# A change to a kernel

A Trainium2 kernel in raw Bass. Each change is traced through the code before it is run; then its result is given, and at the end why.

## The inputs

From the reference program:

~~~python
kernel_name = 'mk_conv_seq_d2_conv_nchw1024_07f928'
~~~

The reference program's inputs, by name, type and shape:

~~~text
x: float32 [2, 1024, 32, 32]
L0_conv_log_A: float32 [32]
L0_conv_w_dt: float32 [32]
L0_conv_b_dt: float32 []
L0_conv_g_ssm: float32 [32, 32]
L0_conv_b_ssm: float32 [32, 32]
L0_conv_g_ffn: float32 [32, 32]
L0_conv_b_ffn: float32 [32, 32]
L0_conv_W1: float32 [1024, 4096]
L0_conv_bb1: float32 [4096]
L0_conv_W2: float32 [4096, 1024]
L0_conv_bb2: float32 [1024]
L1_conv_Wt: float32 [512, 1024]
L1_conv_Wp: float32 [512, 1024]
L1_conv_Wg: float32 [512, 1024]
L1_conv_Wz: float32 [1024, 512]
L1_conv_gn_w: float32 [1024]
L1_conv_gn_b: float32 [1024]
~~~

## The kernel

This version passes the check below. Parts that the changes do not touch are left out, as marked.

~~~python
import math
import concourse.bass as bass
from concourse import mybir
F32 = mybir.dt.float32
F32R = mybir.dt.float32r
ACT = mybir.ActivationFunctionType
ALU = mybir.AluOpType
AX_X = mybir.AxisListType.X
P = 128
HALF = 512
B, S, ED, HID, CP = 2, 1024, 1024, 4096, 512
D = 32
ST, KT = S // P, ED // P
JB = 4
ROUNDS = HID // P // JB
OT = CP // P
RPT = P // D
LN_EPS = 1e-5
GAMMA = 1e-4
ALPHA2 = [(2.0 * GAMMA) ** k / math.factorial(k) * math.exp(-2.0 * GAMMA) for k in range(3)]
W1_SLABS = HID // P
SLABS = 2 * W1_SLABS + 4 * OT
TILES_FF = 2 * W1_SLABS
TILES_GP = TILES_FF + 4 * OT
# ... lines 25 to 32 stand in the diff
    K = 1024
    start = -(-nc.sbuf_base // 64) * 64
    def at(name, offset, shape, dt=F32):
        return nc.alloc_sbuf_tensor_at(name, shape, dt, offset=start + offset)
    acc = at("acc", 0, [P, ST, ED])
    act_hi = at("act_hi", 32 * K, [P, KT, S], F32R)
    act_lo = at("act_lo", 64 * K, [P, KT, S], F32R)
    xe = at("xe", 32 * K, [P, ST, ED])
# ... lines 41 to 44 left out
    xn = at("xn", 96 * K, [P, ST, ED])
# ... lines 46 to 50 left out
    zsb = at("zsb", 128 * K, [P, ST, ED])
# ... lines 52 to 54 left out
    part = at("part", 184 * K, [P, 4, HALF])
    dec = at("dec", 184 * K, [P, 2, S // 4])
    decay = at("decay", 186 * K, [P, S])
    bb2_b = at("bb2_b", 192 * K, [P, ED])
    spread_s = at("spread_s", 196 * K, [P, KT, P])
    o = 200 * K
    const_s = at("const_s", o, [P, P + KT * D]); o += 4 * (P + KT * D)
    ones = at("ones", o, [P, P]); o += 4 * P
    dtw = at("dtw", o, [P, KT, D]); o += 4 * KT * D
    col = at("col", o, [P, COLS]); o += 4 * COLS
    wcol = at("wcol", o, [P, 8]); o += 32
    drow = at("drow", o, [P, 8]); o += 32
    st6 = at("st6", o, [P, ST, 2, 6]); o += 48 * ST
    zst = at("zst", o, [P, 2 * ST, 6]); o += 24 * 2 * ST
# ... lines 69 to 74 stand in the diff
    psum1 = at("psum1", o, [P, 2, OT]); o += 8 * OT
    s3 = at("s3", o, [P, 8]); o += 32
    alpha2 = at("alpha2", o, [P, 8]); o += 32
    coef = at("coef", o, [P, 8]); o += 32
    zmv = at("zmv", o, [P, 8]); o += 32
    zw = at("zw", o, [P, 8]); o += 32
# ... lines 81 to 83 left out
    ident = const_s[:, 0:P]
    mask = const_s[:, P:P + KT * D].rearrange("p (k r) -> p k r", k=KT)
    A = nc.alloc_psum_tensor("A", [P, 4, HALF], F32)
    C = nc.alloc_psum_tensor("C", [P, 4, HALF], F32)
    def pair(t, i):
        return t[:, 2 * (i % 2):2 * (i % 2) + 2, :]
    def flat(ap):
# ... lines 91 to 97 stand in the diff
              "x1_hi", "x1_split", "g_ready", "pg_ready", "p_used", "s3_ready", "tot_done", "coef_ready",
              "t_lin", "t_used", "y_parts", "y_split", "z_ready", "z_stats", "zmv_ready", "mu_done", "mu_ready",
              "zw_ready", "var_done", "zve_ready", "zrstd_ready", "zscale_ready", "zbias_ready", "zn_ready",
              "add_dve", "add_pool", "dve_c", "alpha_ready", "b1_ready"):
        sem[n] = nc.alloc_semaphore(n)
    x_in = [nc.alloc_semaphore(f"x_in{i}") for i in range(ST)]
    slab_in = [sem["slab_in0"], sem["slab_in1"]]
    def slab_pos(g, j):
        return 8 * g + (0, 1, 4, 6)[j]
    W2_POS = (2, 3, 5, 7)
    def load_slab(sp, b, pos, slot, src):
        if not (isinstance(pos, int) and pos + SLABS * b < 2):
            sp.wait_ge(sem["w_ready"], pos + SLABS * b - 1)
# ... lines 111 to 134 stand in the diff
                    load_slab(sp, b, p0, 0, w2[JB * g])
                    load_slab(sp, b, p0 + 1, 1, w2[JB * g + 1])
                    load_slab(sp, b, p0 + 2, 0, slabs[JB * g + 2])
                    load_slab(sp, b, p0 + 3, 1, w2[JB * g + 2])
                    load_slab(sp, b, p0 + 4, 0, slabs[JB * g + 3])
                    load_slab(sp, b, p0 + 5, 1, w2[JB * g + 3])
                    load_slab(sp, b, p0 + 6, 0, slabs[JB * g + 4])
                    load_slab(sp, b, p0 + 7, 1, slabs[JB * g + 5])
                for m in range(W1_SLABS + 2, W1_SLABS + 4 * OT):
                    load_slab(sp, b, m + W1_SLABS, m % 2, slabs[m])
                    if b + 1 < B and m == W1_SLABS + 4 * OT - 2:
                        sp.wait_ge(sem["tileA"], TILES * b + TILES_T)
                        load_x(b + 1, xe, x_in)
                if b + 1 < B:
                    load_slab(sp, b + 1, 0, 0, slabs[0])
                    load_slab(sp, b + 1, 1, 1, slabs[1])
                    sp.wait_ge(sem["tileA"], TILES * (b + 1))
                    load_x(b + 1, xr, [sem["xr_in"]])
                for c in range(ST):
                    name, v = added(b, c)
# ... lines 155 to 160 stand in the diff
            pool.memset(mhalf[:], -0.5).then_inc(sem["ones_ready"], 1)
            def low(b, pos, slot, hi, lo):
                pool.wait_ge(sem["w_hi_ready"], SLABS * b + pos + 1)
                nc.gpsimd.tensor_tensor(lo, raw[:, slot, :], hi.bitcast(F32), ALU.subtract).then_inc(sem["w_ready"], 1)
            def low1(b, pos, ring):
# ... lines 166 to 178 stand in the diff
                for c in range(ST):
                    if added(b, c)[0] == "add_pool":
# ... lines 181 to 199 stand in the diff
                    low(b, 8 * g + 3, 1, w2_hi[:, 1, :], w2_lo[:, 1, :])
                    low(b, 8 * g + 4, 0, w1_hi[:, 0, :], w1_lo[:, 0, :])
                    low(b, 8 * g + 5, 1, w2_hi[:, 2, :], w2_lo[:, 2, :])
                    low(b, 8 * g + 6, 0, w1_hi[:, 1, :], w1_lo[:, 1, :])
                    low(b, 8 * g + 7, 1, w2_hi[:, 3, :], w2_lo[:, 3, :])
                    low(b, 8 * g + 8, 0, w1_hi[:, 0, :], w1_lo[:, 0, :])
                    low(b, 8 * g + 9, 1, w1_hi[:, 1, :], w1_lo[:, 1, :])
# ... lines 207 to 212 stand in the diff
                    low1(b + 1, 1, 1)
            z_out(B - 1)
        @block.scalar
        def _(act):
            def high(b, pos, loads, slot, dst, free):
                act.wait_ge(slab_in[slot], 16 * loads)
                if free:
                    act.wait_ge(sem[free[0]], free[1])
                nc.scalar.activation(dst, raw[:, slot, :], ACT.Copy).then_inc(sem["w_hi_ready"], 1)
            def high1(b, m):
                pos = m if m < 2 else m + W1_SLABS
                last = m - 2 if m >= 2 else m + W1_SLABS + 4 * OT - 2
                done = 2 * (last + 1) if last < W1_SLABS + 3 * OT else TILES_T + 4 * (last - W1_SLABS - 3 * OT + 1)
# ... lines 226 to 232 stand in the diff
                    .then_inc(sem["xnT_ready"], 1)
            def z_norm(b):
                act.wait_ge(sem["zbias_ready"], b + 1)
# ... lines 236 to 241 stand in the diff
            nc.scalar.activation(drow[:, 3:4], drow[:, 1:2], ACT.Copy, scale=-1.0).then_inc(sem["negA_ready"], 1)
            act.wait_ge(sem["negA_ready"], 1)
            act.wait_ge(sem["ones_ready"], 2)
            for h in range(2 * KT):
                transposed(0, h)
            high1(0, 0)
            high1(0, 1)
            for b in range(B):
                act.wait_ge(sem["abs_ready"], b + 1)
                nc.scalar.activation(dec[:, 0, :], dec[:, 0, :], ACT.Exp).then_inc(sem["exp_ready"], 1)
                act.wait_ge(sem["exp_ready"], b + 1)
                nc.scalar.activation(dec[:, 0, :], dec[:, 0, :], ACT.Ln, bias=ones[:, 0:1]).then_inc(sem["log_ready"], 1)
                act.wait_ge(sem["sp_ready"], b + 1)
                act.wait_ge(sem["decay_zero"], b + 1)
                for j in range(4):
                    q = slice(j * D, (j + 1) * D)
                    nc.scalar.activation(decay[q, j * S // 4:(j + 1) * S // 4], dec[q, 1, :], ACT.Exp, scale=drow[q, 3:4])\
# ... lines 259 to 274 stand in the diff
                        u = TILES_FF * b + 8 * g + i
                        act.wait_ge(sem["tileA"], TILES * b + 8 * g + i + 1)
                        if not isinstance(u, int) or u >= 4:
                            act.wait_ge(sem["hid_split"], u - 3)
                        nc.scalar.activation(part[:, i % 4, :], A[:, i % 4, :], ACT.Gelu, bias=b1g[:, j:j + 1])
                        nc.scalar.activation(hid_hi[:, j, n * HALF:(n + 1) * HALF], A[:, i % 4, :], ACT.Gelu,
                                             bias=b1g[:, j:j + 1]).then_inc(sem["gelu_parts"], 1)
                def ff_round(g):
                    n0 = SLABS // 2 * b + 4 * g + 2
                    u0 = TILES * b + 8 * g
                    last = ("tileC", ROWS_Y * b + ST * g + 1)
                    high(b, 8 * g + 2, n0, 0, w2_hi[:, 0, :], last)
                    high(b, 8 * g + 3, n0, 1, w2_hi[:, 1, :], None)
                    act.wait_ge(sem["b1_ready"], ROUNDS * b + g + 1)
                    gelus(g, 0)
                    high(b, 8 * g + 4, n0 + 1, 0, w1_hi[:, 0, :], ("tileA", u0 + 2))
                    high(b, 8 * g + 5, n0 + 1, 1, w2_hi[:, 2, :], None)
                    gelus(g, 1)
                    high(b, 8 * g + 6, n0 + 2, 0, w1_hi[:, 1, :], ("tileA", u0 + 4))
                    high(b, 8 * g + 7, n0 + 2, 1, w2_hi[:, 3, :], None)
                    gelus(g, 2)
                    gelus(g, 3)
                    high(b, 8 * g + 8, n0 + 3, 0, w1_hi[:, 0, :], ("tileA", u0 + 6))
                    high(b, 8 * g + 9, n0 + 3, 1, w1_hi[:, 1, :], ("tileA", u0 + 8))
# ... lines 299 to 302 left out
                for st in range(ST):
                    act.wait_ge(sem["yadded"], ST * ROUNDS * (b + 1) - ST + st + 1)
                    nc.scalar.activation(act_hi[:, st, :], acc[:, st, :], ACT.Copy).then_inc(sem["x1_hi"], 1)
                act.wait_ge(sem["tileC"], ROWS_Y * (b + 1))
                for o in range(OT):
                    for n in range(2):
                        act.wait_ge(sem["tileA"], TILES * b + TILES_FF + 4 * o + n + 1)
                        nc.scalar.activation(gsb[:, o, n * HALF:(n + 1) * HALF], A[:, n, :], ACT.Copy,
                                             accum_out=gsum[:, 2 * o + n:2 * o + n + 1]).then_inc(sem["g_ready"], 1)
                    high1(b, W1_SLABS + 2 * o + 2)
                    high1(b, W1_SLABS + 2 * o + 3)
                for i in range(2 * OT):
                    act.wait_ge(sem["t_used"], 2 * OT * b + i + 1)
                    nc.scalar.activation(part[:, i % 4, :], part[:, i % 4, :], ACT.Identity, bias=coef[:, 0:1])\
                        .then_inc(sem["y_parts"], 1)
                    act.wait_ge(sem["y_parts"], 2 * (2 * OT * b + i) + 1)
                    nc.scalar.activation(hid_hi[:, i // 2, (i % 2) * HALF:(i % 2 + 1) * HALF], part[:, i % 4, :],
                                         ACT.Copy).then_inc(sem["y_parts"], 1)
                    if i % 2:
                        high1(b, W1_SLABS + 2 * OT + 2 + i // 2)
                for i in range(2 * ST):
                    act.wait_ge(sem["tileA"], TILES * b + TILES_T + i + 1)
                    nc.scalar.activation(zsb[:, i // 2, (i % 2) * HALF:(i % 2 + 1) * HALF], A[:, i % 4, :], ACT.Copy)\
                        .then_inc(sem["z_ready"], 1)
                    if b + 1 < B and i >= TR_AT:
                        transposed(b + 1, 2 * (i - TR_AT))
# ... lines 329 to 339 stand in the diff
            chain = [0]
            def link(ins):
                chain[0] += 1
                ins.then_inc(sem["dve_c"], 1)
# ... lines 344 to 351 stand in the diff
                nc.vector.tensor_scalar(dst[:, st, :], src[:, st, :], mv[:, st, 0:1], rstd[:, st:st + 1],
                                        ALU.subtract, ALU.mult).then_inc(sem["norm_ready"], 1)
            def split_part(i, name, v, dst):
                dve.wait_ge(sem[name], v)
                return nc.vector.tensor_tensor(dst[0], part[:, i % 4, :], dst[1].bitcast(F32), ALU.subtract)
            def minus_abs(b):
                dve.wait_ge(sem["dt_done"], b + 1)
                V = C[:, 3, 0:S // 4]
                nc.vector.tensor_scalar(dec[:, 0, :], V, drow[:, 2:3], 0.0, ALU.add, ALU.min)
                nc.vector.tensor_scalar(dec[:, 1, :], V, drow[:, 2:3], 0.0, ALU.add, ALU.max).then_inc(sem["relu_ready"], 1)
                dve.wait_ge(sem["relu_ready"], b + 1)
                nc.vector.tensor_tensor(dec[:, 0, :], dec[:, 0, :], dec[:, 1, :], ALU.subtract).then_inc(sem["abs_ready"], 1)
            def tile_stats(n, st, src):
                for h in range(2):
                    i = nc.vector.bn_stats(st6[:, st, h, :], src[:, st, h * HALF:(h + 1) * HALF])
                i.then_inc(sem["rows_ready"], 1)
            def tile_mv(n, st):
                dve.wait_ge(sem["rows_ready"], n + st + 1)
                nc.vector.bn_aggr(mv[:, st, :], st6[:, st, :, :].rearrange("p a c -> p (a c)")).then_inc(sem["stats"], 1)
            def x_stats(b, st):
                dve.wait_ge(x_in[st], 16 * (b + 1))
# ... lines 373 to 388 stand in the diff
                    nc.vector.tensor_tensor(acc[:, :, c], flat(pair(C, k)).rearrange("p (s c) -> p s c", s=ST),
                                            xr[:, :, c], ALU.add).then_inc(sem["radd_done"], 1)
                lag = 2 if b else 1
                for k in range(KT + lag):
                    if k < KT:
# ... lines 394 to 424 stand in the diff
                        cut = (slice(None), i // 2, slice((i % 2) * HALF, (i % 2 + 1) * HALF))
                        split_part(i, "gelu_parts", TILES_FF * b + 8 * g + i + 1, (hid_lo[cut], hid_hi[cut]))\
                            .then_inc(sem["hid_split"], 1)
                def round_bias(g):
                    nc.vector.tensor_scalar(b1g[:, 0:JB], col[:, bass.ds(C_B1 + JB * g, JB)], 0.0, None, ALU.add)\
                        .then_inc(sem["b1_ready"], 1)
                round_bias(0)
                def add_y(g, st):
                    dve.wait_ge(sem["tileC"], ROWS_Y * b + ST * g + st + 2)
                    nc.vector.tensor_tensor(acc[:, st, :], flat(pair(C, st)), acc[:, st, :], ALU.add)\
                        .then_inc(sem["yadded"], 1)
                def x1_part(st):
                    dve.wait_ge(sem["x1_hi"], ST * b + st + 1)
                    nc.vector.tensor_tensor(act_lo[:, st, :], acc[:, st, :], act_hi[:, st, :].bitcast(F32), ALU.subtract)\
# ... lines 439 to 451 left out
                for o in range(OT):
                    dve.wait_ge(sem["g_ready"], 2 * OT * b + 2 * o + 2)
                    dve.wait_ge(sem["tileA"], TILES * b + TILES_FF + 4 * o + 4)
                    pp = flat(A[:, 2:4, :])
                    nc.vector.tensor_tensor_reduce(out=pg[:, o % 2, :], in0=pp, in1=gsb[:, o, :], scale=1.0, scalar=0.0,
                                                   op0=ALU.mult, op1=ALU.add, accum_out=psum1[:, 0, o:o + 1])\
# ... lines 458 to 461 left out
                    nc.vector.tensor_tensor_reduce(out=ppg[:], in0=pp, in1=pg[:, o % 2, :], scale=1.0, scalar=0.0,
                                                   op0=ALU.mult, op1=ALU.add, accum_out=psum1[:, 1, o:o + 1])\
# ... lines 464 to 468 left out
                nc.vector.tensor_tensor(coef[:, 0:3], C[:, 0, 0:3], alpha2[:, 0:3], ALU.mult).then_inc(sem["coef_ready"], 1)
                dve.wait_ge(sem["coef_ready"], b + 1)
                for i in range(2 * OT + 1):
                    if i < 2 * OT:
                        dve.wait_ge(sem["tileA"], TILES * b + TILES_GP + i + 1)
                        if i >= 4:
                            dve.wait_ge(sem["y_split"], 2 * OT * b + i - 3)
                        nc.vector.tensor_scalar(part[:, i % 4, :], A[:, i % 4, :], coef[:, 2:3], coef[:, 1:2],
                                                ALU.mult, ALU.add).then_inc(sem["t_lin"], 1)
                        dve.wait_ge(sem["t_lin"], 2 * OT * b + i + 1)
                        nc.vector.tensor_tensor(part[:, i % 4, :], A[:, i % 4, :], part[:, i % 4, :], ALU.mult)\
                            .then_inc(sem["t_used"], 1)
                    if i:
                        h = i - 1
                        cut = (slice(None), h // 2, slice((h % 2) * HALF, (h % 2 + 1) * HALF))
                        split_part(h, "y_parts", 2 * (2 * OT * b + i), (hid_lo[cut], hid_hi[cut])).then_inc(sem["y_split"], 1)
                for i in range(2 * ST):
                    dve.wait_ge(sem["z_ready"], 2 * ST * b + i + 1)
                    nc.vector.bn_stats(zst[:, i, :], zsb[:, i // 2, (i % 2) * HALF:(i % 2 + 1) * HALF])\
                        .then_inc(sem["z_stats"], 1)
                    if b + 1 < B:
                        n1 = 2 * ST * (b + 1)
                        if 1 <= i <= 4:
                            x_stats(b + 1, 2 * i - 2)
                            x_stats(b + 1, 2 * i - 1)
                        if i == 4:
# ... lines 495 to 500 stand in the diff
                dve.wait_ge(sem["mu_done"], b + 1)
                link(nc.vector.tensor_scalar(zmv[:, 2:3], A[:, 3, 0:1], 1.0 / P, None, ALU.mult))
                link(nc.vector.tensor_tensor(zmv[:, 3:4], zmv[:, 0:1], zmv[:, 2:3], ALU.subtract))
# ... lines 504 to 510 stand in the diff
                dve.wait_ge(sem["zrstd_ready"], b + 1)
                nc.vector.tensor_scalar(zscale[:], col[:, C_GN:C_GN + ST], zw[:, 3:4], None, ALU.mult)\
                    .then_inc(sem["zscale_ready"], 1)
# ... lines 514 to 523 stand in the diff
                nc.tensor.matmul(dst, hi, rhs_hi, start=first, stop=False)
                nc.tensor.matmul(dst, hi, rhs_lo, start=False, stop=False)
                return nc.tensor.matmul(dst, lo, rhs_hi, start=False, stop=last)
            def slab_tile(bank, ring, n, off=0, kn=KT, width=P, src=(act_hi, act_lo)):
                for k in range(kn):
                    c = slice(k * width + off, k * width + off + P)
                    r = slice(n * HALF, (n + 1) * HALF)
                    last = three(A[:, bank, :], w1_hi[:, ring, c], w1_lo[:, ring, c], src[0][:, k, r], src[1][:, k, r],
# ... lines 532 to 562 stand in the diff
                    pe.wait_ge(sem["zve_ready"], b)
                for k in range(KT + 1):
                    if k < KT:
                        if k >= 2:
                            pe.wait_ge(sem["scanned"], KT * b + k - 1)
                        for n in range(2):
                            i = nc.tensor.matmul(pair(A, k)[:, n, :], spread_s[:, k, :], decay[:, n * HALF:(n + 1) * HALF],
                                                 start=True, stop=True)
                        i.then_inc(sem["bc_done"], 1)
                    if k:
                        pe.wait_ge(sem["scanned"], KT * b + k)
                        if k >= 3:
                            pe.wait_ge(sem["radd_done"], KT * b + k - 2)
                        dst = flat(pair(C, k - 1))
# ... lines 577 to 596 stand in the diff
                        for n in range(2):
# ... lines 598 to 606 stand in the diff
                            pe.wait_ge(sem["yadded"], v - 1)
                        for j in range(JB):
                            if st == 0:
                                pe.wait_ge(sem["w_ready"], SLABS * b + 8 * g + W2_POS[j] + 1)
                                pe.wait_ge(sem["hid_split"], TILES_FF * b + 8 * g + 2 * j + 2)
                            s = slice(st * P, (st + 1) * P)
                            for n in range(2):
                                r = slice(n * HALF, (n + 1) * HALF)
                                ins = three(pair(C, st)[:, n, :], hid_hi[:, j, s], hid_lo[:, j, s], w2_hi[:, j, r],
                                            w2_lo[:, j, r], j == 0, j == JB - 1)
                        ins.then_inc(sem["tileC"], 1)
# ... lines 618 to 620 left out
                def gp_tiles(o):
                    for w in range(2):
                        pe.wait_ge(sem["w_ready"], SLABS * b + 2 * W1_SLABS + 2 * o + w + 1)
                        if isinstance(o, int):
                            pe.wait_ge(sem["gelu_parts"], TILES_FF * (b + 1))
                        elif w == 0:
# ... lines 627 to 629 left out
                        for n in range(2):
                            for k in range(KT):
                                if isinstance(o, int) and w == 0 and n == 0:
                                    pe.wait_ge(sem["x1_split"], ST * b + k + 1)
                                c = slice(k * P, (k + 1) * P)
                                r = slice(n * HALF, (n + 1) * HALF)
                                ins = three(A[:, 2 * w + n, :], w1_hi[:, w, c], w1_lo[:, w, c], act_hi[:, k, r],
                                            act_lo[:, k, r], k == 0, k == KT - 1)
                            ins.then_inc(sem["tileA"], 1)
# ... lines 639 to 649 left out
                nc.tensor.matmul(C[:, 0, 0:3], ones[:], s3[:, 0:3], start=True, stop=True).then_inc(sem["tot_done"], 1)
# ... lines 651 to 656 left out
                for i in range(2 * ST):
# ... lines 658 to 662 left out
                    for k in range(OT):
                        if i < 2:
                            pe.wait_ge(sem["y_split"], 2 * OT * b + 2 * k + n + 1)
                        c = slice(k * 2 * P + sub * P, k * 2 * P + (sub + 1) * P)
                        r = slice(n * HALF, (n + 1) * HALF)
                        ins = three(A[:, i % 4, :], w1_hi[:, q % 2, c], w1_lo[:, q % 2, c], hid_hi[:, k, r],
                                    hid_lo[:, k, r], k == 0, k == OT - 1)
                    ins.then_inc(sem["tileA"], 1)
                    if b + 1 < B and i >= TR_AT:
                        transpose_x(b + 1, i - TR_AT)
                        if i > TR_AT:
                            rows_dt(b + 1, i - TR_AT - 1)
                if b + 1 < B:
                    for k in range(2 * ST - TR_AT, KT):
                        transpose_x(b + 1, k)
                        rows_dt(b + 1, k - 1)
                    rows_dt(b + 1, KT - 1)
                pe.wait_ge(sem["zmv_ready"], b + 1)
                nc.tensor.matmul(A[:, 3, 0:2], ones[:], zmv[:, 0:2], start=True, stop=True).then_inc(sem["mu_done"], 1)
                pe.wait_ge(sem["zw_ready"], b + 1)
                nc.tensor.matmul(A[:, 3, 8:9], ones[:], zw[:, 0:1], start=True, stop=True).then_inc(sem["var_done"], 1)
def kernel(**inputs):
    import numpy as np
    import concourse.bacc as bacc
    from concourse.bass_utils import run_bass_kernel_spmd
    v = {k: np.asarray(a) for k, a in inputs.items()}
# ... lines 689 to 695 left out
    row_of = (np.arange(ED) // D)
    onehot = (row_of[:, None] == np.arange(D)[None, :]).astype(np.float32)
    arrays = {
        "x": v["x"].reshape(B, S, ED),
        "slabs": np.concatenate([slab(v["L0_conv_W1"], P), gp, slab(wt, P), slab(wz, 2 * P)], axis=0),
        "w2": v["L0_conv_W2"].reshape(W1_SLABS, P, ED),
        "cols": np.concatenate([by_tile(v[n].reshape(-1)) for n in (
            "L0_conv_g_ssm", "L0_conv_b_ssm", "L0_conv_g_ffn", "L0_conv_b_ffn", "L0_conv_bb1",
            "L1_conv_gn_w", "L1_conv_gn_b")], axis=1),
        "bb2": v["L0_conv_bb2"].reshape(ED),
        "w_dt": v["L0_conv_w_dt"].reshape(D, 1),
        "log_a": v["L0_conv_log_A"].reshape(D, 1),
        "b_dt": v["L0_conv_b_dt"].reshape(1),
        "consts": np.concatenate([eye, onehot.reshape(KT, P, D).transpose(1, 0, 2).reshape(P, KT * D)], axis=1),
        "spread": np.concatenate([onehot.T] * RPT, axis=0),
# ... lines 711 to 714 left out
    out = nc.dram_tensor("out", (B, S, ED), F32, kind="ExternalOutput").ap()
    build(nc, *args, out)
    r = run_bass_kernel_spmd(nc, [arrays], core_ids=[0])
    return r.results[0]["out"].reshape(B, S, D, D)
~~~

## The check

Each version is built for the chip and then run in the instruction-level simulator with its race detector on. The run must end, and the outputs must be finite and agree with the reference within bounds. A version can fail by a data race, a semaphore race, a deadlock, NaN or inf, wrong values, a read of memory that it has not written, or a refusal by the build. The simulator fills memory that was never written with NaN and refuses most reads of bytes that still belong to an earlier tile.

## Change 1, to the kernel above

~~~diff
--- before.py
+++ after.py
@@ -25,8 +25,11 @@
 TILES_T = TILES_GP + 2 * OT
 TILES = TILES_T + 2 * ST
 ROWS_Y = 1 + ST * ROUNDS
-TR_AT = 9
-CONST_DMAS = 5 + 2 * RPT
+TR_AT = 8
+CONST_DMAS = 3 + 2 * RPT
+ACT_NORM = ST // 2
+NORMS = 2 * ST - ACT_NORM
+ADD_POOL = ST // 2
 C_GS, C_BS, C_GF, C_BF, C_B1, C_GN, C_BN = 0, 8, 16, 24, 32, 64, 72
 COLS = 80
 def build(nc, x, slabs, w2, cols, bb2, w_dt, log_a, b_dt, consts, spread, out):
@@ -69,6 +72,7 @@
     mv = at("mv", o, [P, ST, 2]); o += 8 * ST
     ve = at("ve", o, [P, ST]); o += 4 * ST
     rstd = at("rstd", o, [P, ST]); o += 4 * ST
+    nmr = at("nmr", o, [P, ST]); o += 4 * ST
     mhalf = at("mhalf", o, [P, 8]); o += 32
     b1g = at("b1g", o, [P, 8]); o += 32
     gsum = at("gsum", o, [P, 2 * OT]); o += 8 * OT
@@ -91,7 +95,7 @@
         return ap.rearrange("p a c -> p (a c)")
     sem = {}
     for n in ("const_in", "slab_in0", "slab_in1", "out_done", "ones_ready", "drow_ready", "negA_ready", "dtw_ready",
-              "stats", "rows_ready", "ve_ready", "rstd_ready", "norm_ready", "tr_done", "xnT_ready", "dt_done", "xr_in", "decay_zero", "fn_hi",
+              "stats", "rows_ready", "ve_ready", "rstd_ready", "norm_ready", "tr_done", "xnT_ready", "dt_done", "xr_in", "spread_in", "bb2_in", "fn_lo", "nmr_ready", "norm_act", "decay_zero", "fn_hi",
               "abs_ready", "relu_ready", "exp_ready", "log_ready", "sp_ready", "decay_ready", "bc_done", "scanned",
               "back_done", "radd_done", "bb2_added", "fn_tr_done", "fn_parts", "fn_split",
               "w_hi_ready", "w_ready", "tileA", "gelu_parts", "hid_split", "tileC", "yadded",
@@ -111,24 +115,18 @@
         sp.dma_start(raw[:, slot, :], src).then_inc(slab_in[slot], 16)
     with nc.Block() as block:
         def added(b, c):
-            if b < B - 1:
-                return "add_pool", ST * b + c + 1
-            return ("add_pool", ST * b + c // 2 + 1) if c % 2 else ("add_dve", c // 2 + 1)
+            return ("add_pool" if c % 2 else "add_dve"), ST // 2 * b + c // 2 + 1
         @block.sync
         def _(sp):
             def load_x(b, dst, sems):
                 for st in range(ST):
                     sp.dma_start(dst[:, st, :], x[b, st * P:(st + 1) * P, :]).then_inc(sems[st % len(sems)], 16)
             load_x(0, xe, x_in)
-            for dst, src in ((const_s[:], consts), (col[:], cols), (spread_s[:].rearrange("r k p -> r (k p)"), spread),
-                             (bb2_b[:], bb2.partition_broadcast(P)), (drow[:, 2:3], b_dt.partition_broadcast(P))):
-                sp.dma_start(dst, src).then_inc(sem["const_in"], 16)
-            for q in range(P // D):
-                sp.dma_start(wcol[q * D:(q + 1) * D, 0:1], w_dt).then_inc(sem["const_in"], 16)
-                sp.dma_start(drow[q * D:(q + 1) * D, 0:1], log_a).then_inc(sem["const_in"], 16)
+            sp.dma_start(spread_s[:].rearrange("r k p -> r (k p)"), spread).then_inc(sem["spread_in"], 16)
             load_slab(sp, 0, 0, 0, slabs[0])
             load_slab(sp, 0, 1, 1, slabs[1])
             load_x(0, xr, [sem["xr_in"]])
+            sp.dma_start(bb2_b[:], bb2.partition_broadcast(P)).then_inc(sem["bb2_in"], 16)
             for b in range(B):
                 with sp.Fori(0, ROUNDS) as g:
                     p0 = 8 * g + 2
@@ -155,6 +153,12 @@
                     sp.wait_ge(sem[name], v)
                     sp.dma_start(out[b, c * P:(c + 1) * P, :], zsb[:, c, :]).then_inc(sem["out_done"], 16)
             sp.wait_ge(sem["out_done"], 16 * ST * B)
+        def fn_cut(i):
+            return (slice(None), i % KT, slice(i // KT * HALF, (i // KT + 1) * HALF))
+        def fn_bank(i):
+            if i < KT:
+                return C[:, i % 4, :]
+            return A[:, i - KT + 1, :] if i < KT + 3 else C[:, (i - KT - 3) % 4, :]
         @block.gpsimd
         def _(pool):
             pool.memset(ones[:], 1.0).then_inc(sem["ones_ready"], 1)
@@ -166,13 +170,17 @@
                 low(b, pos, pos_slot(pos), w1_hi[:, ring, :], w1_lo[:, ring, :])
             def pos_slot(pos):
                 return pos % 2
-            def inv_std(n, eps):
+            def inv_std(n, eps, negative_mean=False):
                 for st in range(ST):
                     pool.wait_ge(sem["stats"], n + st + 1)
                     nc.gpsimd.tensor_scalar(ve[:, st:st + 1], mv[:, st, 1:2], eps, None, ALU.add).then_inc(sem["ve_ready"], 1)
                     pool.wait_ge(sem["ve_ready"], n + st + 1)
                     nc.gpsimd.tensor_tensor(rstd[:, st:st + 1], ve[:, st:st + 1], mhalf[:, 0:1], ALU.pow)\
                         .then_inc(sem["rstd_ready"], 1)
+                    if negative_mean and st < ACT_NORM:
+                        pool.wait_ge(sem["rstd_ready"], n + st + 1)
+                        nc.gpsimd.tensor_scalar(nmr[:, st:st + 1], mv[:, st, 0:1], rstd[:, st:st + 1], -1.0, ALU.mult, ALU.mult)\
+                            .then_inc(sem["nmr_ready"], 1)
             def z_out(b):
                 pool.wait_ge(sem["zve_ready"], b + 1)
                 nc.gpsimd.tensor_tensor(zw[:, 3:4], zw[:, 2:3], mhalf[:, 0:1], ALU.pow).then_inc(sem["zrstd_ready"], 1)
@@ -181,19 +189,26 @@
                         pool.wait_ge(sem["zn_ready"], ST * b + c + 1)
                         nc.gpsimd.tensor_tensor(zsb[:, c, :], zsb[:, c, :], acc[:, c, :], ALU.add)\
                             .then_inc(sem["add_pool"], 1)
+            nc.gpsimd.memset(decay[:], 0.0).then_inc(sem["decay_zero"], 1)
             pool.wait_ge(sem["ones_ready"], 2)
             inv_std(0, LN_EPS)
             low1(0, 0, 0)
             low1(0, 1, 1)
             for b in range(B):
                 if b:
-                    pool.wait_ge(sem["y_split"], 2 * OT * b)
-                nc.gpsimd.memset(decay[:], 0.0).then_inc(sem["decay_zero"], 1)
-                if b:
                     z_out(b - 1)
-                inv_std(2 * ST * b + ST, LN_EPS)
+                inv_std(2 * ST * b + ST, LN_EPS, negative_mean=True)
+                for i in range(1, 2 * KT, 2):
+                    cut = fn_cut(i)
+                    pool.wait_ge(sem["fn_hi"], 2 * KT * b + i + 1)
+                    nc.gpsimd.tensor_tensor(act_lo[cut], part[:, i % 4, :], act_hi[cut].bitcast(F32), ALU.subtract)\
+                        .then_inc(sem["fn_lo"], 1)
+                if b == 0:
+                    pool.wait_ge(sem["bb2_in"], 16)
+                pool.wait_ge(sem["norm_act"], 4 * b + 4)
                 for st in range(ST):
-                    pool.wait_ge(sem["norm_ready"], 2 * ST * b + ST + st + 1)
+                    if st >= ACT_NORM:
+                        pool.wait_ge(sem["norm_ready"], NORMS * b + ST + st - ACT_NORM + 1)
                     nc.gpsimd.tensor_tensor(acc[:, st, :], acc[:, st, :], bb2_b[:], ALU.add).then_inc(sem["bb2_added"], 1)
                 with pool.Fori(0, ROUNDS) as g:
                     low(b, 8 * g + 2, 0, w2_hi[:, 0, :], w2_lo[:, 0, :])
@@ -207,6 +222,8 @@
                 for m in range(W1_SLABS + 2, W1_SLABS + 4 * OT):
                     if b + 1 < B and m == W1_SLABS + 4 * OT - 2:
                         inv_std(2 * ST * (b + 1), LN_EPS)
+                        pool.wait_ge(sem["y_split"], 2 * OT * (b + 1))
+                        nc.gpsimd.memset(decay[:], 0.0).then_inc(sem["decay_zero"], 1)
                     low1(b, m + W1_SLABS, m % 2)
                 if b + 1 < B:
                     low1(b + 1, 0, 0)
@@ -226,7 +243,7 @@
                 done += TILES * (b if m >= 2 else b - 1)
                 high(b, pos, SLABS // 2 * b + pos // 2 + 1, pos % 2, w1_hi[:, m % 2, :], ("tileA", done) if done > 0 else None)
             def transposed(b, h):
-                k, n = h // 2, h % 2
+                k, n = h % KT, h // KT
                 act.wait_ge(sem["tr_done"], 2 * KT * b + h + 1)
                 nc.scalar.activation(hs[:, k, n * HALF:(n + 1) * HALF], C[:, h % 3, :], ACT.Identity,
                                      bias=col[:, C_BS + k:C_BS + k + 1], scale=col[:, C_GS + k:C_GS + k + 1])\
@@ -236,6 +253,11 @@
                 for c in range(ST):
                     nc.scalar.activation(zsb[:, c, :], zsb[:, c, :], ACT.Identity, bias=zbias[:, c:c + 1],
                                          scale=zscale[:, c:c + 1]).then_inc(sem["zn_ready"], 1)
+            for dst, src in ((const_s[:], consts), (col[:], cols), (drow[:, 2:3], b_dt.partition_broadcast(P))):
+                act.dma_start(dst, src).then_inc(sem["const_in"], 16)
+            for q in range(RPT):
+                act.dma_start(wcol[q * D:(q + 1) * D, 0:1], w_dt).then_inc(sem["const_in"], 16)
+                act.dma_start(drow[q * D:(q + 1) * D, 0:1], log_a).then_inc(sem["const_in"], 16)
             act.wait_ge(sem["const_in"], 16 * CONST_DMAS)
             nc.scalar.activation(drow[:, 1:2], drow[:, 0:1], ACT.Exp).then_inc(sem["drow_ready"], 1)
             act.wait_ge(sem["drow_ready"], 1)
@@ -259,16 +281,21 @@
                         .then_inc(sem["decay_ready"], 1)
                 if b:
                     z_norm(b - 1)
+                for st in range(ACT_NORM):
+                    act.wait_ge(sem["nmr_ready"], ACT_NORM * b + st + 1)
+                    nc.scalar.activation(xn[:, st, :], acc[:, st, :], ACT.Identity, bias=nmr[:, st:st + 1],
+                                         scale=rstd[:, st:st + 1]).then_inc(sem["norm_act"], 1)
                 for i in range(2 * KT):
                     k = i % KT
                     act.wait_ge(sem["fn_tr_done"], 2 * KT * b + i + 1)
                     if i >= 4:
-                        act.wait_ge(sem["fn_split"], 2 * KT * b + i - 3)
-                    nc.scalar.activation(part[:, i % 4, :], A[:, i % 4, :], ACT.Identity, bias=col[:, C_BF + k:C_BF + k + 1],
+                        act.wait_ge(sem["fn_lo" if i % 2 else "fn_split"], KT * b + (i - 4) // 2 + 1)
+                    nc.scalar.activation(part[:, i % 4, :], fn_bank(i), ACT.Identity, bias=col[:, C_BF + k:C_BF + k + 1],
                                          scale=col[:, C_GF + k:C_GF + k + 1]).then_inc(sem["fn_parts"], 1)
                 if b:
                     act.wait_ge(sem["out_done"], 16 * ST * b)
-                act.wait_ge(sem["fn_split"], 2 * KT * (b + 1))
+                act.wait_ge(sem["fn_split"], KT * (b + 1))
+                act.wait_ge(sem["fn_lo"], KT * (b + 1))
                 def gelus(g, j):
                     for n in range(2):
                         i = 2 * j + n
@@ -329,11 +356,10 @@
                         transposed(b + 1, 2 * (i - TR_AT) + 1)
                     if i % 4 == 3 and i < 8:
                         high1(b, W1_SLABS + 3 * OT + 2 + i // 4)
-                    elif i % 4 == 3 and b + 1 < B:
-                        high1(b + 1, i // 4 - 2)
+                    elif i == 11 and b + 1 < B:
+                        high1(b + 1, 0)
                 if b + 1 < B:
-                    for h in range(2 * (2 * ST - TR_AT), 2 * KT):
-                        transposed(b + 1, h)
+                    high1(b + 1, 1)
             z_norm(B - 1)
         @block.vector
         def _(dve):
@@ -344,8 +370,6 @@
                 dve.wait_ge(sem["dve_c"], chain[0])
             for k in range(3):
                 nc.vector.memset(alpha2[:, k:k + 1], ALPHA2[k]).then_inc(sem["alpha_ready"], 1)
-            dve.wait_ge(sem["const_in"], 16 * CONST_DMAS)
-            nc.vector.tensor_scalar(dtw[:], mask, wcol[:, 0:1], None, ALU.mult).then_inc(sem["dtw_ready"], 1)
             dve.wait_ge(sem["alpha_ready"], 3)
             def normalise(n, st, src, dst):
                 dve.wait_ge(sem["rstd_ready"], n + st + 1)
@@ -373,16 +397,26 @@
                 tile_stats(2 * ST * b, st, xe)
                 if st:
                     tile_mv(2 * ST * b, st - 1)
+            def z_add(b, c):
+                dve.wait_ge(sem["zn_ready"], ST * b + c + 1)
+                nc.vector.tensor_tensor(zsb[:, c, :], zsb[:, c, :], acc[:, c, :], ALU.add).then_inc(sem["add_dve"], 1)
             for st in range(ST):
                 x_stats(0, st)
+                if st >= 2:
+                    normalise(0, st - 2, xe, xe)
+                if st == 3:
+                    dve.wait_ge(sem["const_in"], 16 * CONST_DMAS)
+                    nc.vector.tensor_scalar(dtw[:], mask, wcol[:, 0:1], None, ALU.mult).then_inc(sem["dtw_ready"], 1)
             tile_mv(0, ST - 1)
-            for st in range(ST):
+            for st in range(ST - 2, ST):
                 normalise(0, st, xe, xe)
             minus_abs(0)
+            def softplus(b):
+                dve.wait_ge(sem["log_ready"], b + 1)
+                nc.vector.tensor_tensor(dec[:, 1, :], dec[:, 1, :], dec[:, 0, :], ALU.add).then_inc(sem["sp_ready"], 1)
+            softplus(0)
             for b in range(B):
                 n0 = 2 * ST * b
-                dve.wait_ge(sem["log_ready"], b + 1)
-                nc.vector.tensor_tensor(dec[:, 1, :], dec[:, 1, :], dec[:, 0, :], ALU.add).then_inc(sem["sp_ready"], 1)
                 def residual(k):
                     dve.wait_ge(sem["back_done"], KT * b + k + 1)
                     c = slice(k * P, (k + 1) * P)
@@ -394,31 +428,40 @@
                         dve.wait_ge(sem["bc_done"], KT * b + k + 1)
                         nc.vector.tensor_tensor_scan(hs[:, k, :], flat(pair(A, k)), hs[:, k, :], 0.0, ALU.mult, ALU.add)\
                             .then_inc(sem["scanned"], 1)
+                    if b and k < lag:
+                        for c in (4 * k, 4 * k + 2):
+                            z_add(b - 1, c)
                     if k == lag:
                         dve.wait_ge(sem["xr_in"], 16 * ST * (b + 1))
                         if b:
-                            dve.wait_ge(sem["add_pool"], ST * b)
+                            dve.wait_ge(sem["add_pool"], ADD_POOL * b)
+                            dve.wait_ge(sem["add_dve"], (ST - ADD_POOL) * b)
                     if k >= lag:
                         residual(k - lag)
                 dve.wait_ge(sem["radd_done"], KT * (b + 1))
-                for st in range(ST):
+                def ln_stats(st):
                     tile_stats(n0 + ST, st, acc)
                     if st:
                         tile_mv(n0 + ST, st - 1)
-                    if st >= 3:
-                        normalise(n0 + ST, st - 3, acc, xn)
+                def fn_part(i):
+                    if i < 2 * KT:
+                        dve.wait_ge(sem["fn_parts"], 2 * KT * b + i + 1)
+                        nc.vector.tensor_copy(act_hi[fn_cut(i)], part[:, i % 4, :]).then_inc(sem["fn_hi"], 1)
+                    if i % 2:
+                        h = i - 1
+                        split_part(h, "fn_hi", 2 * KT * b + h + 1, (act_lo[fn_cut(h)], act_hi[fn_cut(h)]))\
+                            .then_inc(sem["fn_split"], 1)
+                for st in range(6):
+                    ln_stats(st)
+                for i in range(4):
+                    fn_part(i)
+                for st in range(6, ST):
+                    ln_stats(st)
                 tile_mv(n0 + ST, ST - 1)
-                for st in range(ST - 3, ST):
+                for st in range(ACT_NORM, ST):
                     normalise(n0 + ST, st, acc, xn)
-                for i in range(2 * KT + 1):
-                    if i < 2 * KT:
-                        cut = (slice(None), i % KT, slice(i // KT * HALF, (i // KT + 1) * HALF))
-                        dve.wait_ge(sem["fn_parts"], 2 * KT * b + i + 1)
-                        nc.vector.tensor_copy(act_hi[cut], part[:, i % 4, :]).then_inc(sem["fn_hi"], 1)
-                    if i:
-                        h = i - 1
-                        cut = (slice(None), h % KT, slice(h // KT * HALF, (h // KT + 1) * HALF))
-                        split_part(h, "fn_hi", 2 * KT * b + h + 1, (act_lo[cut], act_hi[cut])).then_inc(sem["fn_split"], 1)
+                for i in range(4, 2 * KT):
+                    fn_part(i)
                 dve.wait_ge(sem["bb2_added"], ST * (b + 1))
                 def hid_parts(g):
                     for i in range(2 * JB):
@@ -495,6 +538,8 @@
                             tile_mv(n1, ST - 1)
                             for st in range(ST):
                                 normalise(n1, st, xe, xe)
+                if b + 1 < B:
+                    minus_abs(b + 1)
                 dve.wait_ge(sem["z_stats"], 2 * ST * (b + 1))
                 nc.vector.bn_aggr(zmv[:, 0:2], zst[:].rearrange("p a c -> p (a c)")).then_inc(sem["zmv_ready"], 1)
                 dve.wait_ge(sem["zmv_ready"], b + 1)
@@ -504,7 +549,7 @@
                 link(nc.vector.tensor_tensor(zmv[:, 4:5], zmv[:, 3:4], zmv[:, 3:4], ALU.mult))
                 nc.vector.tensor_tensor(zw[:, 0:1], zmv[:, 4:5], zmv[:, 1:2], ALU.add).then_inc(sem["zw_ready"], 1)
                 if b + 1 < B:
-                    minus_abs(b + 1)
+                    softplus(b + 1)
                 dve.wait_ge(sem["var_done"], b + 1)
                 nc.vector.tensor_scalar(zw[:, 2:3], A[:, 3, 8:9], 1.0 / P, LN_EPS, ALU.mult, ALU.add)\
                     .then_inc(sem["zve_ready"], 1)
@@ -514,10 +559,8 @@
                 dve.wait_ge(sem["zscale_ready"], b + 1)
                 link(nc.vector.tensor_scalar(zbias[:], zscale[:], zmv[:, 2:3], -1.0, ALU.mult, ALU.mult))
                 nc.vector.tensor_tensor(zbias[:], zbias[:], col[:, C_BN:C_BN + ST], ALU.add).then_inc(sem["zbias_ready"], 1)
-            for c in range(ST):
-                if added(B - 1, c)[0] == "add_dve":
-                    dve.wait_ge(sem["zn_ready"], ST * (B - 1) + c + 1)
-                    nc.vector.tensor_tensor(zsb[:, c, :], zsb[:, c, :], acc[:, c, :], ALU.add).then_inc(sem["add_dve"], 1)
+            for c in range(0, ST, 2):
+                z_add(B - 1, c)
         @block.tensor
         def _(pe):
             def three(dst, hi, lo, rhs_hi, rhs_lo, first, last):
@@ -532,31 +575,34 @@
                                  k == 0, k == kn - 1)
                 return last.then_inc(sem["tileA"], 1)
             pe.wait_ge(sem["const_in"], 16 * CONST_DMAS)
-            pe.wait_ge(sem["dtw_ready"], 1)
             pe.wait_ge(sem["ones_ready"], 2)
-            def transpose_x(b, k):
+            def transpose_x(b, h):
+                k, n = h % KT, h // KT
                 if k == 0:
-                    pe.wait_ge(sem["norm_ready"], 2 * ST * b + ST)
-                for n in range(2):
-                    h = 2 * k + n
-                    if h >= 3:
-                        pe.wait_ge(sem["xnT_ready"], 2 * KT * b + h - 2)
-                    for q in range(ST // 2):
-                        i = nc.tensor.transpose(C[:, h % 3, q * P:(q + 1) * P],
-                                                xe[:, n * ST // 2 + q, k * P:(k + 1) * P], ident)
-                    i.then_inc(sem["tr_done"], 1)
-            def rows_dt(b, k):
-                pe.wait_ge(sem["xnT_ready"], 2 * KT * b + 2 * k + 2)
-                for j in range(4):
+                    pe.wait_ge(sem["norm_ready"], NORMS * b + ST // 2 * (n + 1))
+                if h >= 3:
+                    pe.wait_ge(sem["xnT_ready"], 2 * KT * b + h - 2)
+                for q in range(ST // 2):
+                    i = nc.tensor.transpose(C[:, h % 3, q * P:(q + 1) * P],
+                                            xe[:, n * ST // 2 + q, k * P:(k + 1) * P], ident)
+                i.then_inc(sem["tr_done"], 1)
+            def rows_dt(b, h):
+                k, n = h % KT, h // KT
+                pe.wait_ge(sem["xnT_ready"], 2 * KT * b + h + 1)
+                for j in (2 * n, 2 * n + 1):
                     i = nc.tensor.matmul(C[j * D:(j + 1) * D, 3, 0:S // 4], dtw[:, k, :],
                                          hs[:, k, j * S // 4:(j + 1) * S // 4], start=k == 0, stop=k == KT - 1)
-                if k == KT - 1:
+                if h == 2 * KT - 1:
                     i.then_inc(sem["dt_done"], 1)
-            for k in range(KT):
-                transpose_x(0, k)
-                if k:
-                    rows_dt(0, k - 1)
-            rows_dt(0, KT - 1)
+            for h in range(2 * KT):
+                transpose_x(0, h)
+                if h == 2:
+                    pe.wait_ge(sem["dtw_ready"], 1)
+                if h >= 2:
+                    rows_dt(0, h - 2)
+            rows_dt(0, 2 * KT - 2)
+            rows_dt(0, 2 * KT - 1)
+            pe.wait_ge(sem["spread_in"], 16)
             for b in range(B):
                 pe.wait_ge(sem["decay_ready"], 4 * (b + 1))
                 if b:
@@ -577,20 +623,25 @@
                         for st in range(ST):
                             i = nc.tensor.transpose(dst[:, st * P:(st + 1) * P], hs[:, k - 1, st * P:(st + 1) * P], ident)
                         i.then_inc(sem["back_done"], 1)
-                for n in range(2):
-                    pe.wait_ge(sem["norm_ready"], 2 * ST * b + ST + (n + 1) * ST // 2)
-                    for k in range(KT):
-                        i = n * KT + k
-                        if i >= 4:
-                            pe.wait_ge(sem["fn_parts"], 2 * KT * b + i - 3)
-                        for q in range(ST // 2):
-                            ins = nc.tensor.transpose(A[:, i % 4, q * P:(q + 1) * P],
-                                                      xn[:, n * ST // 2 + q, k * P:(k + 1) * P], ident)
-                            if i == 0 and q == 0:
-                                ins.then_inc(sem["tileC"], 1)
-                        ins.then_inc(sem["fn_tr_done"], 1)
-                pe.wait_ge(sem["fn_parts"], 2 * KT * (b + 1))
+                def transpose_fn(i):
+                    n, k = i // KT, i % KT
+                    if k == 0 and n == 0:
+                        pe.wait_ge(sem["norm_act"], ACT_NORM * (b + 1))
+                    elif k == 0:
+                        pe.wait_ge(sem["norm_ready"], NORMS * (b + 1))
+                    if 4 <= i < KT:
+                        pe.wait_ge(sem["fn_parts"], 2 * KT * b + i - 3)
+                    elif i >= KT + 3:
+                        pe.wait_ge(sem["fn_parts"], 2 * KT * b + (i - 6 if i < KT + 7 else KT + 4))
+                    for q in range(ST // 2):
+                        ins = nc.tensor.transpose(fn_bank(i)[:, q * P:(q + 1) * P],
+                                                  xn[:, n * ST // 2 + q, k * P:(k + 1) * P], ident)
+                        if i == 0 and q == 0:
+                            ins.then_inc(sem["tileC"], 1)
+                    ins.then_inc(sem["fn_tr_done"], 1)
                 pe.wait_ge(sem["radd_done"], KT * (b + 1))
+                for i in range(2 * KT - 1):
+                    transpose_fn(i)
                 def ff_round(g):
                     for j in range(JB):
                         pe.wait_ge(sem["w_ready"], SLABS * b + slab_pos(g, j) + 1)
@@ -598,9 +649,12 @@
                             i = 2 * j + n
                             if not isinstance(g, int) or g or i >= 4:
                                 pe.wait_ge(sem["gelu_parts"], TILES_FF * b + 8 * g + i - 3)
-                            if isinstance(g, int) and g == 0 and j == 0:
-                                pe.wait_ge(sem["fn_split"], 2 * KT * b + KT * (n + 1))
+                            if isinstance(g, int) and j == 0:
+                                pe.wait_ge(sem["fn_split"], KT * b + KT // 2 * (n + 1))
+                                pe.wait_ge(sem["fn_lo"], KT * b + KT // 2 * (n + 1))
                             slab_tile(i % 4, j % 2, n)
+                            if isinstance(g, int) and i == 0:
+                                transpose_fn(2 * KT - 1)
                     for st in range(ST):
                         v = ST * ROUNDS * b + ST * g + st
                         if not isinstance(v, int) or v >= 2:
~~~

### Trace

1. Hunks in order.
- Constants: TR_AT 9→8, CONST_DMAS 13→11, and new ACT_NORM=4, NORMS=12, ADD_POOL=4.
- A new `nmr` column buffer, 32 bytes per partition.
- New semaphores spread_in, bb2_in, fn_lo, nmr_ready, norm_act.
- `added` alternates Pool and DVE for every batch. The sync queue keeps spread and bb2; the other constants move to the ACT queue.
- `fn_bank` spreads the FFN transposes over C and A banks.
- Pool: `inv_std` may write nmr; the decay memset moves; Pool makes the odd fn low parts; the bb2 add waits differently.
- ACT: `transposed` maps k=h%8, n=h//8; ACT normalises tiles 0..3; fn parts read fn_bank; the tail of `transposed` calls goes.
- DVE: dtw is made later, normalise is interleaved, z_add, softplus and fn_part are new, and minus_abs moves.
- PE: `transpose_x` and `rows_dt` now take h; the batch-0 prologue is rewritten; transpose_fn is new; the first ff tile interleaves fn 15.

2. Constant loads. The ACT queue starts 3 DMAs plus 2 for each of q=0..3, which is 11. CONST_DMAS = 3+2*4 = 11, so `16 * CONST_DMAS` = 176 is exactly the full count. spread has its own semaphore, awaited by `pe.wait_ge(sem["spread_in"], 16)` before the first `spread_s` matmul; bb2 is awaited by Pool before its first add. Both are covered.

3. Batch-0 prologue on PE. `for h in range(2 * KT)` gives h=0..15 with bank h%3. Reuse from h=3 waits xnT_ready h-2, meaning h-3 was consumed. At h=0 norm_ready is 4, at h=8 it is 8. rows_dt runs h=0..13 in the loop, then 14 and 15. h=15 satisfies `if h == 2 * KT - 1` and increments dt_done to 1. C bank 3 accumulates in quadrants j=0,1 for n=0 and j=2,3 for n=1, each starting at k==0, so no start clears another open quadrant. Batch 0 begins properly.

4. FFN normalisation counts, b=0. ACT increments norm_act four times, DVE increments norm_ready for st=4..7, giving 8+4=12=NORMS. Pool waits `NORMS * b + ST + st - ACT_NORM + 1`: st=4 gives 9, st=7 gives 12. These agree. nmr is written by Pool after the rstd_ready wait, and ACT waits nmr_ready st+1 before reading it. The bb2 add overwrites acc[0..3] only after norm_act 4. No fault.

5. fn banks. i=0..7 use C[i%4], 8..10 use A[1..3], 11..14 use C[0..3], 15 uses C[0]. i=11 waits fn_parts 5, covering i=4, the last user of C[0]. i=14 waits 8, covering i=7. i=15 waits 12, covering i=11. For A[1..3] the PE has already waited for all scans. The first ff tile writes A[0]; tile 1 waits fn_split 8 and fn_lo 8, which implies all 16 parts were read.

6. part reuse, i≥4. Even i waits fn_split (i-4)//2+1 and odd i waits fn_lo likewise: i=5 needs fn_lo 1, the low part of i=1. Pool's low part waited fn_hi, so DVE's copy had finished too. DVE runs fn_part 0..3 before ln_stats 6; those need norm_act 4, hence stats of st=3, produced in ln_stats(4). No cycle arises here.

7. Now the callers of the changed PE helpers. Is `transpose_x` called anywhere besides the prologue? It is, inside the z loop, in lines outside every hunk:
`transpose_x(b + 1, i - TR_AT)`, `rows_dt(b + 1, i - TR_AT - 1)`, then `for k in range(2 * ST - TR_AT, KT):` and `rows_dt(b + 1, KT - 1)`.
They passed k when one call did both halves. Under the new definition the argument is h. B=2, so this runs for b=0.

8. Running it for b=0. i=8..15 call transpose_x(1, 0..7), and i=9..15 call rows_dt(1, 0..6). The tail range is range(8, 8), empty. The final call is rows_dt(1, 7). So h=8..15 is never issued for batch 1. tr_done stops at 16+8 = 24, and dt_done stays 1, because h==15 never comes.

9. The ACT side. Its z loop calls `transposed(b + 1, 2 * (i - TR_AT))` and the odd one for i=8..15, hence h=0..15. Does it get as far as h=8? At i=8, h=0,1 need PE z tiles 8 and 9; PE's bank reuse goes back four tiles, and ACT has copied enough. At i=11, h=6,7 need PE to pass tile 15, whose bank A[3] was last read by ACT's copy of tile 11, already issued earlier in the same trip. (The z loop's bank waits, lines 658 to 662, are left out.) high1(1,0) waits tileA for z tile 12, available. At i=12 ACT copies tile 12, raising z_ready to 13, then h=8 waits `tr_done` >= 16+8+1 = 25. Only PE increments tr_done, and PE has issued its last one.

10. The others at that point. PE finishes rows_dt(1,7) and waits `zmv_ready` 1. DVE needs z_ready 14 for i=13, which ACT never gives, so zmv_ready never comes. Even without the ACT wait, `minus_abs(b + 1)` would wait dt_done 2 for ever. PE waits on DVE, DVE on ACT, ACT on PE. The sync engine waits on the outputs behind them.

11. Remaining places. The decay memset for batch 1 waits y_split 8 after inv_std(16); stats come at DVE i=4, and slab 46, which Pool delays, is first needed by z tile 8, so that order is sound. The even/odd z_add split matches `added`: four each, and residual waits 4 on both. nmr's growth is small. The z lines for batch 1 are never reached.

12. Weighing. No race or bad value was found in batch 0; the stall at the z loop of batch 0 is certain on every schedule, because the number of tr_done increments is fixed at 24 and a wait asks for 25. The forecast is a deadlock with ACT waiting on tr_done, PE on zmv_ready and DVE on z_ready.

Verdict before the run: it deadlocks (chance of passing: 3 in 100).

### Result

The version deadlocked.

~~~text
DeadlockException: Deadlock detected!
simulate(): machine quiescent with 43 timeline(s) still parked — deadlock:
  core 0 I-1187: parked on SemWait { wait: SyncWait { sync_type: semaphore, id: 113, ant_name: Some("tr_done"), wait_mode: sem_ge_imm, wait_value: Some(25), wait_reg: None }, receive_overhead_ns: 8 }
  core 0 I-2027: parked on SemWait { wait: SyncWait { sync_type: semaphore, id: 157, ant_name: Some("z_ready"), wait_mode: sem_ge_imm, wait_value: Some(14), wait_reg: None }, receive_overhead_ns: 7 }
[cut]
~~~

## Trying a fix

Steps 7 to 9 found this. ACT's `tr_done` wait for 25 is h=8 of batch 1, while PE stops at 24; DVE's `z_ready` wait for 14 follows from it. The message is cut after these two. The z loop must pass h=0..15 to both PE helpers.

~~~diff
--- before.py
+++ after.py
@@ -724,12 +724,11 @@
                     ins.then_inc(sem["tileA"], 1)
                     if b + 1 < B and i >= TR_AT:
-                        transpose_x(b + 1, i - TR_AT)
-                        if i > TR_AT:
-                            rows_dt(b + 1, i - TR_AT - 1)
+                        for h in (2 * (i - TR_AT), 2 * (i - TR_AT) + 1):
+                            transpose_x(b + 1, h)
+                            if h >= 2:
+                                rows_dt(b + 1, h - 2)
                 if b + 1 < B:
-                    for k in range(2 * ST - TR_AT, KT):
-                        transpose_x(b + 1, k)
-                        rows_dt(b + 1, k - 1)
-                    rows_dt(b + 1, KT - 1)
+                    rows_dt(b + 1, 2 * KT - 2)
+                    rows_dt(b + 1, 2 * KT - 1)
                 pe.wait_ge(sem["zmv_ready"], b + 1)
                 nc.tensor.matmul(A[:, 3, 0:2], ones[:], zmv[:, 0:2], start=True, stop=True).then_inc(sem["mu_done"], 1)
~~~

Trips 8 to 15 now issue h=0..15, so `tr_done` reaches 32 and `dt_done` reaches 2. In each trip PE waits at most for ACT's two copies of the trip before, so no cycle forms. `norm_ready` 16 and 20 come from DVE's trip 4. The risk lies in batch 1, which has not run yet, and in left-out overlays of `hs`, written one trip earlier than before; the counts traced there agree. Chance of passing: 85 in 100.

The patched version passed the check.

The run confirms that the repaired counts let the simulated program end with right values in both batches; the patched version was not run on a chip. The patch cures the fault and adds no order beyond the helpers' own waits. The interleaving of the transposes with the z tiles and TR_AT = 8 stay, and the printed code shows no other caller to mend. The other hunks passed only together. The left-out overlays of `hs` remain unseen. The forecast's "one trip earlier" holds only for the first write to `hs`: the first half for k = 6 moves from trip 15 to trip 11, and that for k = 7 from after the loop to trip 11, while the second half for k = 0 moves from trip 9 to trip 12.

## Why change 1 failed

The deciding rule comes from the code: a wait for at least a count can end only if the increments issued in all reach that count. Before the change the same call text was right, because each `transpose_x` call looped over both n: k = 0..6 in the z loop and k = 7 in the tail gave the 16 increments for batch 1. A chip would hang too (not run); the Trainium skill's page on debugging hangs lists unsatisfiable semaphore waits as a cause.

The trace in hindsight. Steps 7 to 9 decided it. The message does not print the value of `tr_done`, so the 24 rests on the count from the code. The parked `z_ready` wait agrees with step 10's link through DVE.

Step 9 has one slip: "waits tileA for z tile 12, available". For m = 0, last is 46 and the wait is TILES_T + 12, so in the zero-based numbering used there it is z tile 11. The conclusion stands.

Step 11's "first needed by z tile 8" concerns PE waits in left-out lines, though `high1`'s arithmetic agrees. Step 9 itself marked the z loop's left-out bank waits. The patched version's pass shows no fault in the FFN bank, `part` and `decay` orders of steps 5, 6 and 11, in the simulator at least.

To carry over. When a change alters what one call of a helper covers, such as a whole index becoming half of one, find every caller, unedited ones included, and count total increments against the largest value awaited in each batch.
